# Three-block graph network with relational, mean and edge-feature message passing

A Trainium2 kernel in raw Bass, and a series of changes to it. Each change is traced through the code, then its result is given.

The kernel runs each engine as its own instruction stream and orders the streams with hand-counted semaphores. The first block multiplies node rows by three relation weights, stores them in `xr_d`, gathers one row per edge into the ring `G`, and sums the rows into PSUM with one-hot matmuls; it also builds the adjacency `AT`. The `NL1` loop runs `mean_layer`, which aggregates `X` through `AT` and splits each operand into a `HI` and a `LO` half so that three matmuls stand for one product. The `NL2` loop gathers rows again, sums them per destination, and applies two products with a normalisation between them. A last `mean_layer` feeds a gated output with a layer normalisation; `XS`, which holds the halves of `X`, reuses the bytes of `G`.

## The inputs

The reference program's inputs, by name, type and shape:

~~~text
x: float32 [625, 512]
src: int32 [10000]
dst: int32 [10000]
edge_type_3: int32 [10000]
edge_weight1: float32 [10000, 1]
node_type_3: int32 [625]
L0_gnn_W_rel: float32 [3, 512, 512]
L0_gnn_b_rel: float32 [3, 512]
L0_gnn_W_self: float32 [3, 512, 512]
L0_gnn_b_self: float32 [3, 512]
L1_gnn_W_l: float32 [3, 512, 512]
L1_gnn_W_r: float32 [3, 512, 512]
L1_gnn_b: float32 [3, 512]
L1_gnn_ln_g: float32 [3, 512]
L1_gnn_ln_b: float32 [3, 512]
L2_gnn_eps: float32 [4]
L2_gnn_We: float32 [4, 1, 512]
L2_gnn_be: float32 [4, 512]
L2_gnn_W1: float32 [4, 512, 512]
L2_gnn_b1: float32 [4, 512]
L2_gnn_gamma: float32 [4, 512]
L2_gnn_beta: float32 [4, 512]
L2_gnn_W2: float32 [4, 512, 512]
L2_gnn_b2: float32 [4, 512]
L3_gnn_W_l: float32 [512, 512]
L3_gnn_W_r: float32 [512, 512]
L3_gnn_b: float32 [512]
~~~

## The kernel

This version passes the check below. Parts that the changes do not touch are left out, as marked.

~~~python
from contextlib import ExitStack
import numpy as np
import concourse.bass as bass
from concourse import mybir
ALU = mybir.AluOpType
ACT = mybir.ActivationFunctionType
AX_X = mybir.AxisListType.X
F32 = mybir.dt.float32
F16 = mybir.dt.float16
BF16 = mybir.dt.bfloat16
F32R = mybir.dt.float32r
I32 = mybir.dt.int32
P = 128
N = 625
D = 512
E = 10000
NT = -(-N // P)
NP = NT * P
LAST = N - (NT - 1) * P
KT = D // P
HALF = NP // 2
EP = 125
EC = E // EP
RING = 12
GRP = 4
TE = -(-((E - NT) // P + NT) // RING) * RING
PASSES = TE // RING
PACK = 6
BITS = 3
BASE = 1 << BITS
OR = 6
ZR = 4
RECW = 5
HJOBS = ((0, 0), (1, 0), (0, 1), (1, 1), (2, 0), (2, 1), (3, 0), (3, 1))
HBANKS = (0, 1, 2, 3, 4, 7, 5, 6)
HI, LO = 0, 1
THREE = ((HI, HI), (HI, LO), (LO, HI))
LN_EPS = 1e-5
NREL = 3
TRJOBS = NT + 2
NL1 = 3
NL2 = 4
class Chain:
    def __init__(self, eng, sem):
        self.eng, self.sem, self.n, self.reg = eng, sem, 0, None
    def link(self, ins):
        self.n += 1
        ins.then_inc(self.sem, 1)
        self.eng.wait_ge(self.sem, self.n if self.reg is None else self.reg + self.n)
    def enter(self, reg_part):
        self.reg, self.start = reg_part, self.n
    def leave(self, per, times):
        assert self.n - self.start == per, (self.n - self.start, per)
        self.reg = None
        self.n = self.start + per * times
def build(nc, x, src, dst, etype, ew, ntype, weights, b_rel, b_self, b1_l1, ln_g, ln_b,
          eps, we, be, cols, b2, b3, out):
    rec_d = nc.dram_tensor("edge_records", (P * TE, 4), I32).ap()
    xr_d = nc.dram_tensor("rel_rows", (NREL * NP, D), F32).ap()
    xg_d = nc.dram_tensor("gine_rows", (NP, D), F32).ap()
    with ExitStack() as ctx:
        def sb(name, shape, dt=F32):
            return ctx.enter_context(nc.sbuf_tensor(name, shape, dt))
        def sem(name):
            return ctx.enter_context(nc.semaphore(name))
        B = sb("block_in", [P, NT, D])
        X = sb("x_cur", [P, NT, D])
        H = sb("work", [P, NT, D])
        XT = sb("xT", [P, 2, KT, NP], F32R)
        GT = sb("gT", [P, 2, KT, NP], F32R)
        HR = H[:, :, :].rearrange("p t d -> p (t d)").rearrange("p (k n) -> p k n", k=KT)
        AT = sb("adjT", [P, 2, NT, NP], F32R)
        AN = X
        AN_tail = sb("adj_tail", [P, NT, P])
        W = [sb(f"w{i}", [P, 2, KT, D], F32R) for i in range(2)]
        ROW = [sb(f"row{i}", [P, D]) for i in range(6)]
        Z = sb("edge_rows", [P, ZR, D])
        assert ZR == KT
        WS = [sb("w_stage", [P, KT, D]), Z]
        S = [sb(f"onehot_dst{i}", [P, P]) for i in range(ZR)]
        SB = [sb(f"onehot_dst_b{i}", [P, P], BF16) for i in range(OR)]
        OS = [sb(f"onehot_src{i}", [P, NP], BF16) for i in range(OR)]
        RS = sb("records", [P, TE, 4], I32)
# ... lines 84 to 89 left out
        REC = sb("rec_sb", [EP, EC, RECW], I32)
        PAD = RS
# ... lines 92 to 121 left out
        with ExitStack() as ring:
            G = [ring.enter_context(nc.sbuf_tensor(f"gathered{i}", [P, D], F32)) for i in range(RING)]
        XS = sb("x_parts", [P, 2, NT, D], F32R)
        ps = ctx.enter_context(nc.psum_tensor("ps", [P, 8, D], F32))
        ps_tail = ps[:, 5:7, :].rearrange("p a n -> p (a n)")
        def adj_part(part, a):
            bank = ps[:, 5 + a % 3, :]
            if a < NT:
                return AT[:, part, 0:KT, a * P:(a + 1) * P], bank.rearrange("p (c d) -> p c d", d=P)
            if a == NT:
                return AT[:, part, KT, 0:D], bank
            return AT[:, part, KT, D:NP], bank[:, 0:P]
        consts = sem("consts")
        tri0 = sem("tri0")
        edges_in = sem("edges_in")
        small_in = sem("small_in")
        x_in = sem("x_in")
        tail_clear = sem("tail_clear")
        pad_made = sem("pad_made")
        pad_out = sem("pad_out")
        ws_in = [sem(f"w_stage{i}_in") for i in range(2)]
        w_hi = sem("w_hi")
        w_split = sem("w_split")
        xs_hi = sem("xs_hi")
        xs_made = sem("xs_made")
        row_in = [sem(f"row{i}_in") for i in range(6)]
        dve = sem("dve_chain")
        dve_step = sem("dve_step")
        lcol_made = sem("lcol_made")
        tot_made = sem("tot_made")
        pre_made = sem("pre_made")
        pre_read = sem("pre_read")
        rec_made = sem("rec_made")
        scat = sem("scattered")
        sp_step = sem("sp_step")
        pool_step = sem("pool_step")
        rec_in = sem("rec_in")
        rec_ok = sem("rec_ok")
        bucket_made = sem("bucket_made")
        oh_made = sem("onehots_made")
        oh_used = sem("onehots_used")
        cnt_done = sem("counts_done")
        cnt_out = sem("counts_out")
        deg_made = sem("degrees_made")
        adj_scaled = sem("adj_scaled")
        adj_tr = sem("adj_tr")
        adj_hi = sem("adj_hi")
        adj_out = sem("adj_out")
        tr_done = sem("tr_done")
        tr_hi = sem("tr_hi")
        tr_out = sem("tr_out")
        prod_done = sem("prod_done")
        prod_out = sem("prod_out")
        xr_out = sem("xr_out")
        ring_free = sem("ring_free")
        gath = [sem(f"gath{i}") for i in range(RING)]
        s_made = sem("onehot_made")
        z_free = sem("z_free")
        z_made = sem("z_relu")
        acc_open = sem("acc_open")
        acc_done = sem("acc_done")
        x_made = sem("x_made")
        b_made = sem("b_made")
        ln_var = sem("ln_var")
        ln_sd = sem("ln_sd")
        agg_done = sem("agg_done")
        agg_hi = sem("agg_hi")
        agg_out = sem("agg_out")
        we_ok = sem("we_ok")
        xp_made = sem("xp_made")
        xg_out = sem("xg_out")
        g_made = sem("g_made")
# ... lines 194 to 208 left out
        def _(sp):
            def w_load(j):
                sp.dma_start(WS[j % 2][:, :, :], weights[j].rearrange("(k p) n -> p k n", p=P))\
                    .then_inc(ws_in[j % 2], 16)
            def w_load_of(l, j):
                sp.dma_start(WS[j % 2][:, :, :],
                             weights[bass.ds(2 * l + j, 1), :, :].rearrange("o (k p) n -> p (o k) n", p=P))\
                    .then_inc(ws_in[j % 2], 16)
            def row_load(i, r):
                sp.dma_start(ROW[i][:, :], r.broadcast_to([P, D])).then_inc(row_in[i], 16)
            for t, d in ((e_dst, dst), (e_src, src), (e_typ, etype), (e_w, ew)):
                sp.dma_start(t[:, :], d).then_inc(edges_in, 16)
# ... lines 221 to 226 left out
            sp.dma_start(nti[:, :], ntype).then_inc(small_in, 16)
            sp.dma_start(eps1[:, :], eps.broadcast_to([P, NL2])).then_inc(small_in, 16)
            sp.dma_start(colt[:, :, :, :], cols).then_inc(small_in, 16)
            sp.wait_ge(pad_made, 1)
# ... lines 231 to 251 left out
            with sp.Fori(0, NL1) as l:
                sp.wait_ge(x_made, l * NT + NT)
                sp.sem_inc(sp_step, 1)
                for i, r in ((0, b1_l1), (1, ln_g), (2, ln_b)):
                    sp.dma_start(ROW[i][:, :], r[bass.ds(l, 1), :].broadcast_to([P, D])).then_inc(row_in[i], 16)
                for j in (0, 1):
                    sp.wait_ge(w_split, 2 * l + 7 + j)
# ... lines 259 to 262 left out
            with sp.Fori(0, NL2) as l:
                for n in range(NT):
                    sp.wait_ge(xp_made, l * NT + n + 1)
                    sp.dma_start(xg_d[n * P:(n + 1) * P, :], H[:, n, :]).then_inc(xg_out, 16)
                sp.dma_start(ROW[5][:, :], b2[bass.ds(l, 1), :].broadcast_to([P, D])).then_inc(row_in[5], 16)
                sp.dma_start(ROW[4][:, :], be[bass.ds(l + 1, 1), :].broadcast_to([P, D])).then_inc(row_in[4], 16)
                sp.wait_ge(we_ok, l + 1)
                sp.sem_inc(sp_step, 1)
                sp.dma_start(ROW[3][:, :], we[bass.ds(l + 1, 1), :].broadcast_to([P, D])).then_inc(row_in[3], 16)
                sp.wait_ge(w_split, 2 * l + 13)
                sp.sem_inc(sp_step, 1)
# ... lines 274 to 282 left out
            sp.wait_ge(o_out, 16 * NT)
            sp.wait_ge(row_in[3], 16 * (NL2 + 2))
            sp.wait_ge(row_in[4], 16 * (NL2 + 2))
        @block.gpsimd
        def _(gp):
            gp.memset(tri[:, :], 1.0).then_inc(tri0, 1)
            gp.memset(ident[:, :], 0.0).then_inc(tri0, 1)
            gp.memset(ones[:, :], 1.0).then_inc(consts, 1)
            gp.wait_ge(tri0, 2)
            gp.affine_select(out=tri[:, :], in_=tri[:, :], compare_op=ALU.is_gt, fill=0.0, base=0,
                             pattern=[[1, P]], channel_multiplier=-1).then_inc(consts, 1)
            gp.affine_select(out=ident[:, :], in_=ident[:, :], compare_op=ALU.not_equal, fill=1.0, base=0,
                             pattern=[[-1, P]], channel_multiplier=1).then_inc(consts, 1)
            gp.iota(iota_f[:, :], [[1, P]], base=0, channel_multiplier=0,
                    allow_small_or_imprecise_dtypes=True).then_inc(consts, 1)
            gp.iota(iota_h[:, :], [[1, NP]], base=0, channel_multiplier=0,
                    allow_small_or_imprecise_dtypes=True).then_inc(consts, 1)
            gp.iota(iota_t[:, :], [[1, TE]], base=0, channel_multiplier=0,
                    allow_small_or_imprecise_dtypes=True).then_inc(consts, 1)
            gp.wait_ge(pad_out, 16)
            gp.wait_ge(rec_made, 1)
            for c in range(EC):
                gp.indirect_dma_start(rec_d, bass.IndirectOffsetOnAxis(ap=REC[:, c, 4:5], axis=0),
                                      REC[:, c, 0:4], None).then_inc(scat, 16)
            def gather(table, column, used):
                for t in range(TE):
                    if t % GRP == 0:
                        gp.wait_ge(ring_free, used + t + GRP)
                        gp.sem_inc(pool_step, 1)
                    gp.indirect_dma_start(G[t % RING][:, :], None, table,
                                          bass.IndirectOffsetOnAxis(ap=RS[:, t, column:column + 1], axis=0))\
                        .then_inc(gath[t % RING], 16)
            gp.sem_inc(ring_free, RING)
            gp.wait_ge(rec_in, 16)
            gp.wait_ge(xr_out, 16 * NREL * NT)
            gather(xr_d, 1, 0)
            with gp.Fori(0, NL2) as l:
                gp.wait_ge(xg_out, (l + 1) * (16 * NT))
                gp.sem_inc(pool_step, 1)
                gather(xg_d, 0, l * TE + TE)
        @block.tensor
        def _(pe):
            def transposes(bank, rows, n=None):
                for k in range(KT):
                    mm = pe.transpose(ps[:, bank, k * P:(k + 1) * P], rows[:, k * P:(k + 1) * P], ident[:, :])
                mm.then_inc(tr_done, 1)
            def natural(bank, lt, w, n, first=True, last=True):
                for k in range(KT):
                    for a, b in THREE:
                        mm = pe.matmul(ps[:, bank, :], lt[:, a, k, n * P:(n + 1) * P], w[:, b, k, :],
                                       start=first and k == 0 and (a, b) == THREE[0],
                                       stop=last and k == KT - 1 and (a, b) == THREE[-1])
                return mm
            def zeros(bank, open_):
                return pe.matmul(ps[:, bank, :], zero[:, 0:P], zero[:, :], start=open_, stop=not open_)
            def buckets(i, k):
                word = pe.value_load(packed[0:1, bass.ds(i * (RING // PACK) + k // PACK, 1)],
                                     min_val=0, max_val=BASE ** PACK - 1)
                return [pe.snap((word >> (BITS * m)) & (BASE - 1), min_val=0, max_val=NT - 1) for m in range(PACK)]
            pe.wait_ge(consts, 6)
            pe.wait_ge(tot_made, 1)
            tot = run[:, :, EC - 1]
            pe.matmul(ps[:, 7, 0:NT], tri[:, :], tot, start=True, stop=True)
            pe.matmul(ps[:, 7, NT:2 * NT], ones[:, :], tot, start=True, stop=True).then_inc(pre_made, 1)
            pe.wait_ge(x_in, 16 * NT)
            for n in range(NT):
# ... lines 349 to 363 left out
            with pe.Fori(0, PASSES) as i:
                for k in range(RING):
# ... lines 366 to 372 left out
                    pe.matmul(ps_tail[:, bass.ds(b * P, P)], SB[k % OR][:, :], OS[k % OR][:, D:NP],
                              start=False, stop=False, skip_group_check=True).then_inc(oh_used, 1)
            for b in range(7):
                mm = zeros(b, False)
# ... lines 377 to 380 left out
            with pe.Fori(0, PASSES) as i:
                for k in range(RING):
# ... lines 383 to 389 left out
                    pe.matmul(ps[:, b, :], S[k % ZR][:, :], G[k][:, :],
                              start=False, stop=False, skip_group_check=True).then_inc(ring_free, 1)
            for b in range(NT):
                zeros(b, False).then_inc(acc_done, 1)
            for a in range(TRJOBS):
                if a < NT:
# ... lines 396 to 405 left out
            def mean_layer(l, last_x, wcount):
                for n in range(NT):
                    pe.wait_ge(x_made, last_x + n + 1)
                    transposes((2 + n) % 5, X[:, n, :])
                for a in range(2 * KT):
                    f, hf = divmod(a, 2)
                    if a == 0:
                        pe.wait_ge(adj_out, TRJOBS)
                    if a >= 3:
                        pe.wait_ge(tr_out, wcount["tr"] + a - 2)
                    for n in range(NT):
                        if a == 0:
                            pe.wait_ge(xs_made, wcount["xs"] + n + 1)
                        for p, q in THREE:
                            mm = pe.matmul(ps[:, (5, 6, 7, 2, 3, 4, 0, 1)[a], 0:HALF],
                                           XS[:, p, n, f * P:(f + 1) * P],
                                           AT[:, q, n, hf * HALF:(hf + 1) * HALF],
                                           start=n == 0 and (p, q) == THREE[0],
                                           stop=n == NT - 1 and (p, q) == THREE[-1])
                    mm.then_inc(agg_done, 1)
                pe.wait_ge(tr_out, wcount["tr"] + NT)
                for n in range(NT):
                    if n == 0:
                        pe.wait_ge(agg_out, wcount["agg"] + 3)
                        pe.wait_ge(w_split, wcount["w"] + 1)
                    if n == 3:
                        pe.wait_ge(agg_out, wcount["agg"] + 2 * KT)
                    natural((5, 6, 7, 0, 1)[n], XT, W[0], n, last=False)
                    if n == 0:
                        pe.wait_ge(agg_out, wcount["agg"] + 2 * KT)
                        pe.wait_ge(w_split, wcount["w"] + 2)
                    natural((5, 6, 7, 0, 1)[n], GT, W[1], n, first=False).then_inc(prod_done, 1)
            with pe.Fori(0, NL1) as l:
                mean_layer(l, l * NT, {"tr": l * NT + NT, "agg": l * (2 * KT), "w": l * 2 + 6, "xs": l * NT})
            T2 = NT + NL1 * NT
            X2 = NT + NL1 * NT + NT
            with pe.Fori(0, NL2) as l:
# ... lines 443 to 445 left out
                with pe.Fori(0, PASSES) as i:
                    for k in range(RING):
# ... lines 448 to 453 left out
                        pe.matmul(ps[:, b, :], S[k % ZR][:, :], Z[:, k % ZR, :],
                                  start=False, stop=False, skip_group_check=True).then_inc(z_free, 1)
                for b in range(NT):
                    zeros(b, False).then_inc(acc_done, 1)
                for n in range(NT):
                    pe.wait_ge(g_made, l * NT + n + 1)
                    if n >= 3:
                        pe.wait_ge(tr_out, l * NT + T2 + n - 2)
                    transposes(5 + n % 3, H[:, n, :])
                pe.wait_ge(w_split, l * 2 + 13)
                for a, (o, hf) in enumerate(HJOBS):
                    if a == 0:
                        pe.wait_ge(tr_out, l * NT + T2 + 3)
                    if a == 2:
                        pe.wait_ge(tr_out, l * NT + T2 + NT)
                    for k in range(KT):
                        for p, q in THREE:
                            mm = pe.matmul(ps[:, HBANKS[a], 0:HALF],
                                           W[0][:, p, k, o * P:(o + 1) * P],
                                           GT[:, q, k, hf * HALF:(hf + 1) * HALF],
                                           start=k == 0 and (p, q) == THREE[0],
                                           stop=k == KT - 1 and (p, q) == THREE[-1])
                    mm.then_inc(ht_done, 1)
                pe.wait_ge(w_split, l * 2 + 14)
                pe.wait_ge(ht_raw, l * (2 * KT) + NT)
                for k in range(KT):
                    pe.wait_ge(ht_out, l * KT + k + 1)
                    for n in range(NT):
                        for p, q in THREE:
                            mm = pe.matmul(ps[:, n, :], XT[:, p, k, n * P:(n + 1) * P], W[1][:, q, k, :],
                                           start=k == 0 and (p, q) == THREE[0],
                                           stop=k == KT - 1 and (p, q) == THREE[-1])
                        if k == KT - 1:
                            mm.then_inc(prod_done, 1)
            mean_layer(NL1, X2 + NL2 * NT,
                       {"tr": T2 + NL2 * NT, "agg": NL1 * 2 * KT, "w": 20, "xs": NT + NL1 * NT})
        @block.scalar
        def _(act):
            def tr_evac(bank, to, n, count):
                act.wait_ge(tr_done, count)
                nc.scalar.copy(to[:, HI, :, n * P:(n + 1) * P],
                               ps[:, bank, :].rearrange("p (k m) -> p k m", k=KT)).then_inc(tr_hi, 1)
            def w_high(j, landed, done):
                act.wait_ge(ws_in[j % 2], landed)
                if done is not None:
                    act.wait_ge(prod_done, done)
                for k in range(KT):
                    ins = nc.scalar.copy(W[j % 2][:, HI, k, :], WS[j % 2][:, k, :])
                ins.then_inc(w_hi, 1)
            def x_high(n, count):
                act.wait_ge(x_made, count)
                nc.scalar.copy(XS[:, HI, n, :], X[:, n, :]).then_inc(xs_hi, 1)
            def root(count, n):
                act.wait_ge(ln_var, count)
                nc.scalar.activation(sd[:, n:n + 1], mv[:, n, 1:2], ACT.Sqrt, bias=epst[:, 0:1])\
                    .then_inc(ln_sd, 1)
# ... lines 510 to 521 left out
            for n in range(NT):
                nc.scalar.activation(AN[:, n, :], AN[:, n, :], ACT.Identity, scale=rstd[:, n:n + 1])
                nc.scalar.activation(AN_tail[:, n, :], AN_tail[:, n, :], ACT.Identity, scale=rstd[:, n:n + 1])\
                    .then_inc(adj_scaled, 1)
            def block_end(ln_before, x_before, parts, adj=False):
                for n in range(NT if not adj else TRJOBS):
                    if adj:
                        act.wait_ge(adj_tr, n + 1)
                        to, of = adj_part(HI, n)
                        nc.scalar.copy(to, of).then_inc(adj_hi, 1)
                    if n < NT:
                        root(ln_before + n + 1, n)
                for n in range(NT):
                    if parts:
                        x_high(n, x_before + n + 1)
                    act.wait_ge(x_made, x_before + n + 1)
                    nc.scalar.copy(B[:, n, :], X[:, n, :]).then_inc(b_made, 1)
            block_end(0, 0, True, True)
            def mean_layer(tr, agg, landed, done):
                for n in range(NT):
                    tr_evac((2 + n) % 5, XT, n, tr + n + 1)
                w_high(0, landed, done)
                w_high(1, landed, None)
                for a in range(2 * KT):
                    f, hf = divmod(a, 2)
                    act.wait_ge(agg_done, agg + a + 1)
                    nc.scalar.copy(GT[:, HI, f, hf * HALF:(hf + 1) * HALF],
                                   ps[:, (5, 6, 7, 2, 3, 4, 0, 1)[a], 0:HALF]).then_inc(agg_hi, 1)
# ... lines 550 to 557 left out
            with act.Fori(0, NL2) as l:
                act.wait_ge(row_in[3], l * 16 + 32)
                act.wait_ge(x_made, l * NT + X2)
                nc.scalar.copy(we_psum, ROW[3][:, :]).then_inc(we_ok, 1)
                w_high(0, l * 16 + 112, l * NT + (2 * NREL + NL1) * NT)
                w_high(1, l * 16 + 112, None)
# ... lines 564 to 569 left out
                def root_h(o):
                    act.wait_ge(bn_var, l * KT + o + 1)
                    nc.scalar.activation(sd[:, o:o + 1], mv[:, o, 1:2], ACT.Sqrt, bias=epst[:, 0:1])\
                        .then_inc(bn_sd, 1)
                def h_high(o):
                    act.wait_ge(ht_norm, l * KT + o + 1)
                    nc.scalar.activation(XT[:, HI, o, :], HR[:, o, :], ACT.Relu).then_inc(ht_hi, 1)
                act.wait_ge(lcol_made, l + 1)
                for a, (o, hf) in enumerate(HJOBS):
# ... lines 579 to 596 left out
        def _(v):
# ... lines 598 to 625 left out
            link(v.tensor_tensor_scan(base[:, 1, :], base[:, 0, :], base[:, 3, :], 0.0, ALU.add, ALU.add))
            link(v.tensor_tensor(base[:, 2, :], base[:, 1, :], base[:, 0, :], ALU.subtract))
            link(v.tensor_scalar(base[:, 2, :], base[:, 2, :], float(P), -1.0, ALU.mult, ALU.add))
            ins = v.tensor_tensor(base[:, 3, :], base[:, 2, :], ps[:, 7, 0:NT], ALU.add)
            link(ins)
            v.sem_inc(pre_read, 1)
            for b in range(NT):
                ins = v.scalar_tensor_tensor(out=run[:, b, :], in0=run[:, b, :], scalar=base[0:EP, 3, b:b + 1],
# ... lines 634 to 637 left out
            v.tensor_scalar(ti2[:, :], ti[:, :], P - 1, None, ALU.bitwise_and)
            link(v.tensor_scalar(ti[:, :], ti[:, :], 7, None, ALU.arith_shift_right))
            v.scalar_tensor_tensor(out=REC[:, :, 4], in0=ti2[:, :], scalar=float(TE), in1=ti[:, :],
                                   op0=ALU.mult, op1=ALU.add).then_inc(rec_made, 1)
            def tr_low(bank, to, n, count):
                v.wait_ge(tr_hi, count)
                v.tensor_tensor(to[:, LO, :, n * P:(n + 1) * P], ps[:, bank, :].rearrange("p (k m) -> p k m", k=KT),
                                to[:, HI, :, n * P:(n + 1) * P].bitcast(F32), ALU.subtract).then_inc(tr_out, 1)
            def w_low(j, count):
                v.wait_ge(w_hi, count)
                v.tensor_tensor(W[j % 2][:, LO, :, :], WS[j % 2][:, :, :], W[j % 2][:, HI, :, :].bitcast(F32),
                                ALU.subtract).then_inc(w_split, 1)
            def x_low(n, count):
                v.wait_ge(xs_hi, count)
                v.tensor_tensor(XS[:, LO, n, :], X[:, n, :], XS[:, HI, n, :].bitcast(F32),
                                ALU.subtract).then_inc(xs_made, 1)
            for n in range(NT):
                tr_low(n, XT, n, n + 1)
            w_low(0, 1)
            v.wait_ge(consts, 6)
            link(v.tensor_scalar(tf[:, 0, :], iota_t[:, :], base[0:1, 1, 0:1], None, ALU.is_ge))
            for b in range(1, NT - 1):
                link(v.scalar_tensor_tensor(out=tf[:, b % 2, :], in0=iota_t[:, :], scalar=base[0:1, 1, b:b + 1],
                                            in1=tf[:, 1 - b % 2, :], op0=ALU.is_ge, op1=ALU.add))
            of_tile = tf[:, (NT - 2) % 2, :].rearrange("o (g m) -> o g m", m=PACK)
            word = tf[:, 1 - (NT - 2) % 2, 0:TE // PACK]
            link(v.tensor_copy(word, of_tile[:, :, 0]))
            for m in range(1, PACK):
# ... lines 666 to 672 left out
            for t in range(NREL):
                v.wait_ge(row_in[3 + t], 16)
            for q in range(NREL * NT):
                r, n = divmod(q, NT)
                if n == 0:
                    w_low(r + 1, r + 2)
                v.wait_ge(prod_done, q + 1)
                v.wait_ge(row_in[r], 16)
                to = G[q][:, :] if q < RING else X[:, q - RING, :]
                v.tensor_tensor(to, ps[:, (5 + q) % 8, :], ROW[r][:, :], ALU.add).then_inc(prod_out, 1)
                if r == 0:
                    link(v.tensor_scalar(H[:, n, :], ROW[3][:, :], mask[:, 0, n:n + 1], None, ALU.mult))
# ... lines 685 to 712 left out
            def adj_low(a):
                v.wait_ge(adj_hi, a + 1)
                to, of = adj_part(LO, a)
                v.tensor_tensor(to, of, adj_part(HI, a)[0].bitcast(F32), ALU.subtract).then_inc(adj_out, 1)
            v.sem_inc(z_free, ZR)
            with v.Fori(0, PASSES) as i:
# ... lines 719 to 722 left out
            def stats(rows, n):
                link(v.bn_stats(st[:, n, 0, :], rows))
                v.sem_inc(dve_step, 1)
                v.bn_aggr(mv[:, n, :], st[:, n, 0, :]).then_inc(ln_var, 1)
            def normed(to, rows, n, ln_count):
                v.wait_ge(ln_sd, ln_count)
                link(v.reciprocal(rstd[:, n:n + 1], sd[:, n:n + 1]))
                return v.tensor_scalar(to, rows, mv[:, n, 0:1], rstd[:, n:n + 1], ALU.subtract, ALU.mult)
            for n in range(NT):
                v.wait_ge(acc_done, n + 1)
                link(v.tensor_tensor(H[:, n, :], ps[:, n, :], H[:, n, :], ALU.add))
                link(v.scalar_tensor_tensor(out=H[:, n, :], in0=H[:, n, :], scalar=0.0, in1=B[:, n, :],
                                            op0=ALU.max, op1=ALU.add))
                stats(H[:, n, :], n)
                adj_low(n)
            for n in range(NT):
                v.wait_ge(adj_tr, n + 1)
                normed(X[:, n, :], H[:, n, :], n, n + 1).then_inc(x_made, 1)
                if n < TRJOBS - NT:
                    adj_low(NT + n)
                if n:
                    x_low(n - 1, n)
            x_low(NT - 1, NT)
            def mean_parts(tr, agg, w):
                for n in range(NT):
                    tr_low((2 + n) % 5, XT, n, tr + n + 1)
                w_low(0, w + 1)
                w_low(1, w + 2)
                for a in range(2 * KT):
                    f, hf = divmod(a, 2)
                    v.wait_ge(agg_hi, agg + a + 1)
                    v.tensor_tensor(GT[:, LO, f, hf * HALF:(hf + 1) * HALF],
                                    ps[:, (5, 6, 7, 2, 3, 4, 0, 1)[a], 0:HALF],
                                    GT[:, HI, f, hf * HALF:(hf + 1) * HALF].bitcast(F32),
                                    ALU.subtract).then_inc(agg_out, 1)
            def block_end(ln_before):
                for n in range(NT):
                    link(v.tensor_tensor(H[:, n, :], X[:, n, :], B[:, n, :], ALU.add))
                    stats(H[:, n, :], n)
                for n in range(NT):
                    normed(X[:, n, :], H[:, n, :], n, ln_before + n + 1).then_inc(x_made, 1)
            v.wait_ge(b_made, NT)
            PER1 = 6 * NT
            with v.Fori(0, NL1) as l:
                chain.enter(l * PER1)
                mean_parts(l * NT + NT, l * (2 * KT), l * 2 + 6)
                for n in range(NT):
                    v.wait_ge(prod_done, l * NT + 2 * NREL * NT + n + 1)
                    if n == 0:
                        for i in range(3):
                            v.wait_ge(row_in[i], l * 16 + 32)
                    link(v.tensor_tensor(H[:, n, :], ps[:, (5, 6, 7, 0, 1)[n], :], ROW[0][:, :], ALU.add))
                    stats(H[:, n, :], n)
                    link(normed(H[:, n, :], H[:, n, :], n, l * NT + NT + n + 1))
                    link(v.tensor_tensor(H[:, n, :], H[:, n, :], ROW[1][:, :], ALU.mult))
                    link(v.tensor_tensor(H[:, n, :], H[:, n, :], ROW[2][:, :], ALU.add))
                    ins = v.scalar_tensor_tensor(out=X[:, n, :], in0=H[:, n, :], scalar=0.0, in1=X[:, n, :],
                                                 op0=ALU.max, op1=ALU.add)
                    ins.then_inc(x_made, 1)
                    if n:
                        x_low(n - 1, l * NT + NT + n)
                x_low(NT - 1, l * NT + NT + NT)
                chain.leave(PER1, NL1)
            block_end(NT + NL1 * NT)
            v.wait_ge(row_in[4], 32)
            X2 = NT + NL1 * NT + NT
            T2 = NT + NL1 * NT
            for n in range(NT):
                v.wait_ge(x_made, X2 - NT + n + 1)
                v.tensor_tensor(H[:, n, :], X[:, n, :], ROW[4][:, :], ALU.add).then_inc(xp_made, 1)
            v.wait_ge(b_made, 2 * NT)
            PER2 = 6 * KT + NT
            with v.Fori(0, NL2) as l:
                chain.enter(l * PER2)
                v.tensor_copy(lcol[:, :, :], colt[:, :, bass.ds(l, 1), :].rearrange("p a o k -> p a (o k)"))\
                    .then_inc(lcol_made, 1)
                v.wait_ge(we_ok, l + 1)
                v.sem_inc(dve_step, 1)
                w_low(0, l * 2 + 13)
                w_low(1, l * 2 + 14)
                v.wait_ge(w_split, l * 2 + 14)
                v.sem_inc(dve_step, 1)
                with v.Fori(0, PASSES) as i:
                    for k in range(RING):
                        v.wait_ge(z_free, (l * PASSES + i) * RING + k + 1)
# ... lines 808 to 814 left out
                def g(n):
                    v.wait_ge(acc_done, l * NT + NT + n + 1)
                    v.scalar_tensor_tensor(out=H[:, n, :], in0=X[:, n, :], scalar=eps1[:, bass.ds(l, 1)],
                                           in1=ps[:, n, :], op0=ALU.mult, op1=ALU.add).then_inc(g_made, 1)
# ... lines 819 to 823 left out
                def h_stats(o, hf):
                    v.wait_ge(ht_raw, l * (2 * KT) + HJOBS.index((o, hf)) + 1)
                    link(v.bn_stats(st[:, o, hf, :], HR[:, o, 0:HALF] if hf == 0 else HR[:, o, HALF:N]))
                def h_norm(o):
                    v.wait_ge(bn_sd, l * KT + o + 1)
                    link(v.reciprocal(rstd[:, o:o + 1], sd[:, o:o + 1]))
                    link(v.tensor_tensor(sc[:, 0, o:o + 1], rstd[:, o:o + 1], lcol[:, 1, o:o + 1], ALU.mult))
                    link(v.tensor_tensor(msc[:, o:o + 1], mv[:, o, 0:1], sc[:, 0, o:o + 1], ALU.mult))
                    link(v.tensor_tensor(sc[:, 1, o:o + 1], lcol[:, 2, o:o + 1], msc[:, o:o + 1], ALU.subtract))
                    v.tensor_scalar(HR[:, o, :], HR[:, o, :], sc[:, 0, o:o + 1], sc[:, 1, o:o + 1], ALU.mult,
                                    ALU.add).then_inc(ht_norm, 1)
                def h_low(o):
                    v.wait_ge(ht_hi, l * KT + o + 1)
                    v.scalar_tensor_tensor(out=XT[:, LO, o, :], in0=HR[:, o, :], scalar=0.0,
                                           in1=XT[:, HI, o, :].bitcast(F32), op0=ALU.max,
                                           op1=ALU.subtract).then_inc(ht_out, 1)
                for o in range(KT):
                    h_stats(o, 0)
                    if o:
                        h_norm(o - 1)
                    h_stats(o, 1)
                    v.sem_inc(dve_step, 1)
                    v.bn_aggr(mv[:, o, :], st[:, o, :, :].rearrange("p a s -> p (a s)")).then_inc(bn_var, 1)
                    if o:
                        h_low(o - 1)
                h_norm(KT - 1)
                h_low(KT - 1)
                v.wait_ge(row_in[5], l * 16 + 32)
                v.wait_ge(row_in[4], l * 16 + 48)
                for n in range(NT):
                    v.wait_ge(prod_done, l * NT + (2 * NREL + NL1) * NT + n + 1)
                    link(v.tensor_tensor(X[:, n, :], ps[:, n, :], ROW[5][:, :], ALU.add))
                    v.scalar_tensor_tensor(out=H[:, n, :], in0=X[:, n, :], scalar=0.0, in1=ROW[4][:, :],
                                           op0=ALU.max, op1=ALU.add).then_inc(xp_made, 1)
                chain.leave(PER2, NL2)
            v.wait_ge(x_made, X2 + NL2 * NT)
            block_end(NT + NL1 * NT + NT)
            for n in range(NT):
                x_low(n, NT + NL1 * NT + n + 1)
            mean_parts(T2 + NL2 * NT, NL1 * 2 * KT, 20)
            v.wait_ge(row_in[0], 16 * (NL1 + 2))
            v.wait_ge(b_made, 3 * NT)
            PR3 = (2 * NREL + NL1 + NL2) * NT
            for n in range(NT):
                v.wait_ge(prod_done, PR3 + n + 1)
                v.tensor_tensor(H[:, n, :], ps[:, (5, 6, 7, 0, 1)[n], :], ROW[0][:, :], ALU.add).then_inc(sg_in, 1)
                v.wait_ge(sg_out, n + 1)
                link(v.tensor_tensor(X[:, n, :], X[:, n, :], H[:, n, :], ALU.mult))
                link(v.tensor_tensor(X[:, n, :], X[:, n, :], B[:, n, :], ALU.add))
                stats(X[:, n, :], n)
            for n in range(NT):
                normed(H[:, n, :], X[:, n, :], n, NT + NL1 * NT + NT + NT + n + 1).then_inc(o_made, 1)
def kernel(**inputs):
    import concourse.bacc as _bacc
    from concourse.bass_utils import run_bass_kernel_spmd as _run
    a = {k: np.asarray(v) for k, v in inputs.items()}
    nodes = np.pad(a["node_type_3"], (0, NP - N)).reshape(NT, P).T
    cols = np.stack([a["L2_gnn_" + c].reshape(NL2, KT, P).transpose(2, 0, 1) for c in ("b1", "gamma", "beta")],
                    axis=1)
    again = lambda r: np.concatenate([r, r[:1]])
    pairs = [(a["L1_gnn_W_r"][i].T, a["L1_gnn_W_l"][i].T) for i in range(NL1)]
    pairs += [(a["L2_gnn_W1"][i], a["L2_gnn_W2"][i]) for i in range(NL2)]
    pairs += [(a["L3_gnn_W_r"], a["L3_gnn_W_l"])]
# ... lines 887 to 898 left out
    for name, v in given.items():
        arrays[f"in_{name}"] = np.ascontiguousarray(v)
        args.append(nc.dram_tensor(f"in_{name}", v.shape, mybir.dt.from_np(v.dtype), kind="ExternalInput").ap())
    args.append(nc.dram_tensor("out_0", (N, D), F32, kind="ExternalOutput").ap())
# ... lines 903 to 905 left out
~~~

## The check

Each version is built for the chip and then run in the instruction-level simulator with its race detector on. The run must end, and the outputs must be finite and agree with the reference within bounds. A version can fail by a data race (a PSUM bank conflict among them), a semaphore race, a deadlock, NaN or inf, wrong values, a read of memory that it has not written, or a refusal by the build. The simulator fills memory that was never written with NaN and refuses most reads of bytes that still belong to an earlier tile.

## Change 1, to the kernel above

~~~diff
--- before.py
+++ after.py
@@ -316,10 +316,21 @@
             gp.wait_ge(rec_in, 16)
             gp.wait_ge(xr_out, 16 * NREL * NT)
             gather(xr_d, 1, 0)
+            def x_lows(count):
+                for n in range(NT):
+                    gp.wait_ge(xs_hi, count + n + 1)
+                    gp.sem_inc(pool_step, 1)
+                    gp.tensor_tensor(XS[:, LO, n, :], X[:, n, :], XS[:, HI, n, :].bitcast(F32),
+                                     ALU.subtract).then_inc(xs_made, 1)
+            x_lows(0)
+            with gp.Fori(0, NL1) as l:
+                x_lows(l * NT + NT)
+            gp.wait_ge(xs_made, NT + NL1 * NT)
             with gp.Fori(0, NL2) as l:
                 gp.wait_ge(xg_out, (l + 1) * (16 * NT))
                 gp.sem_inc(pool_step, 1)
                 gather(xg_d, 0, l * TE + TE)
+            x_lows(NT + NL1 * NT)
         @block.tensor
         def _(pe):
             def transposes(bank, rows, n=None):
@@ -647,10 +658,6 @@
                 v.wait_ge(w_hi, count)
                 v.tensor_tensor(W[j % 2][:, LO, :, :], WS[j % 2][:, :, :], W[j % 2][:, HI, :, :].bitcast(F32),
                                 ALU.subtract).then_inc(w_split, 1)
-            def x_low(n, count):
-                v.wait_ge(xs_hi, count)
-                v.tensor_tensor(XS[:, LO, n, :], X[:, n, :], XS[:, HI, n, :].bitcast(F32),
-                                ALU.subtract).then_inc(xs_made, 1)
             for n in range(NT):
                 tr_low(n, XT, n, n + 1)
             w_low(0, 1)
@@ -740,9 +747,6 @@
                 normed(X[:, n, :], H[:, n, :], n, n + 1).then_inc(x_made, 1)
                 if n < TRJOBS - NT:
                     adj_low(NT + n)
-                if n:
-                    x_low(n - 1, n)
-            x_low(NT - 1, NT)
             def mean_parts(tr, agg, w):
                 for n in range(NT):
                     tr_low((2 + n) % 5, XT, n, tr + n + 1)
@@ -779,9 +783,6 @@
                     ins = v.scalar_tensor_tensor(out=X[:, n, :], in0=H[:, n, :], scalar=0.0, in1=X[:, n, :],
                                                  op0=ALU.max, op1=ALU.add)
                     ins.then_inc(x_made, 1)
-                    if n:
-                        x_low(n - 1, l * NT + NT + n)
-                x_low(NT - 1, l * NT + NT + NT)
                 chain.leave(PER1, NL1)
             block_end(NT + NL1 * NT)
             v.wait_ge(row_in[4], 32)
@@ -858,8 +859,6 @@
                 chain.leave(PER2, NL2)
             v.wait_ge(x_made, X2 + NL2 * NT)
             block_end(NT + NL1 * NT + NT)
-            for n in range(NT):
-                x_low(n, NT + NL1 * NT + n + 1)
             mean_parts(T2 + NL2 * NT, NL1 * 2 * KT, 20)
             v.wait_ge(row_in[0], 16 * (NL1 + 2))
             v.wait_ge(b_made, 3 * NT)
~~~

The change moves the subtraction that fills the `LO` half of `XS` from the vector engine's `x_low` to a new gpsimd helper, `x_lows`. Two things are to be checked: whether gathers into `G` and the `x_lows` writes of `XS`, which share bytes, stay ordered, and whether `block_end` after the `NL1` loop writes `X` only once `x_lows` has read it.

`XS` is allocated after the `ring` stack closes and so lies on `G`. `x_lows(0)` waits on `xs_hi`, which `x_high` raises after `x_made`; the first block's `normed` calls follow all five waits on `acc_done`, whose `zeros` follow the matmuls that read `G`. Later `gp.wait_ge(xs_made, NT + NL1 * NT)` waits for 20, so no gather of the `NL2` loop starts before 20 tiles are made. This place holds.

Trip `l` of `x_lows` raises `xs_made` to `l * 5 + 10`. The `NL1` trips of `mean_layer` wait for counts up to 5, 10 and 15, and `prod_done` carries that to the vector writes of `X` inside the loop. Counts 16 to 20 get no vector wait: `block_end` waits on its chain and on `ln_sd`, which scalar's `root` raises. Its `normed` therefore overwrites `X` unordered with gpsimd's reads, a data race.

The final `mean_layer` waits for 21 to 25, so no product uses those `LO` tiles and a chip's output would not change; the detector refuses the write regardless.

Verdict: it fails with a data race.

Result: the version failed with a data race.

~~~text
RaceCondition: Single-core race (core 0)
WRITE(x_cur) without proper synchronization with prior op READ(x_cur) which is Pool instruction #193, but this WRITE is only synchronized with Pool instructions through #192.
Prior Instruction I-823 :  PL TensorTensor out=[dt.float32r@x_parts_set+2560:[[5120, 128], [1, 512]]] in=[dt.float32@x_cur_set:[[2560, 128], [1, 512]], dt.float32@x_parts_set:[[5120, 128], [1, 512]]] op=AluOpType.subtract  update:S[xs_made]++1
[cut]
~~~

## Change 2, to the kernel above

~~~diff
--- before.py
+++ after.py
@@ -316,10 +316,21 @@
             gp.wait_ge(rec_in, 16)
             gp.wait_ge(xr_out, 16 * NREL * NT)
             gather(xr_d, 1, 0)
+            def x_lows(count):
+                for n in range(NT):
+                    gp.wait_ge(xs_hi, count + n + 1)
+                    gp.sem_inc(pool_step, 1)
+                    gp.tensor_tensor(XS[:, LO, n, :], X[:, n, :], XS[:, HI, n, :].bitcast(F32),
+                                     ALU.subtract).then_inc(xs_made, 1)
+            x_lows(0)
+            with gp.Fori(0, NL1) as l:
+                x_lows(l * NT + NT)
+            gp.wait_ge(xs_made, NT + NL1 * NT)
             with gp.Fori(0, NL2) as l:
                 gp.wait_ge(xg_out, (l + 1) * (16 * NT))
                 gp.sem_inc(pool_step, 1)
                 gather(xg_d, 0, l * TE + TE)
+            x_lows(NT + NL1 * NT)
         @block.tensor
         def _(pe):
             def transposes(bank, rows, n=None):
@@ -647,10 +658,6 @@
                 v.wait_ge(w_hi, count)
                 v.tensor_tensor(W[j % 2][:, LO, :, :], WS[j % 2][:, :, :], W[j % 2][:, HI, :, :].bitcast(F32),
                                 ALU.subtract).then_inc(w_split, 1)
-            def x_low(n, count):
-                v.wait_ge(xs_hi, count)
-                v.tensor_tensor(XS[:, LO, n, :], X[:, n, :], XS[:, HI, n, :].bitcast(F32),
-                                ALU.subtract).then_inc(xs_made, 1)
             for n in range(NT):
                 tr_low(n, XT, n, n + 1)
             w_low(0, 1)
@@ -740,9 +747,6 @@
                 normed(X[:, n, :], H[:, n, :], n, n + 1).then_inc(x_made, 1)
                 if n < TRJOBS - NT:
                     adj_low(NT + n)
-                if n:
-                    x_low(n - 1, n)
-            x_low(NT - 1, NT)
             def mean_parts(tr, agg, w):
                 for n in range(NT):
                     tr_low((2 + n) % 5, XT, n, tr + n + 1)
@@ -779,10 +783,8 @@
                     ins = v.scalar_tensor_tensor(out=X[:, n, :], in0=H[:, n, :], scalar=0.0, in1=X[:, n, :],
                                                  op0=ALU.max, op1=ALU.add)
                     ins.then_inc(x_made, 1)
-                    if n:
-                        x_low(n - 1, l * NT + NT + n)
-                x_low(NT - 1, l * NT + NT + NT)
                 chain.leave(PER1, NL1)
+            v.wait_ge(xs_made, NT + NL1 * NT)
             block_end(NT + NL1 * NT)
             v.wait_ge(row_in[4], 32)
             X2 = NT + NL1 * NT + NT
@@ -858,8 +860,6 @@
                 chain.leave(PER2, NL2)
             v.wait_ge(x_made, X2 + NL2 * NT)
             block_end(NT + NL1 * NT + NT)
-            for n in range(NT):
-                x_low(n, NT + NL1 * NT + n + 1)
             mean_parts(T2 + NL2 * NT, NL1 * 2 * KT, 20)
             v.wait_ge(row_in[0], 16 * (NL1 + 2))
             v.wait_ge(b_made, 3 * NT)
~~~

The change moves the `LO` subtraction for `XS` from the vector engine to gpsimd's `x_lows`, and makes the vector engine wait on `xs_made` after the `NL1` loop. Two things are to be checked: whether every later vector write of `X` follows the `x_lows` read of that tile, and whether `XS` and `G`, which share bytes, are each overwritten only after their readers finish.

In `NL1` trip `l` the vector writes of `X` wait on `prod_done`. PE raises it after aggregation matmuls that waited on `xs_made` up to `l * 5 + 5`, and matmuls complete in program order (the Trainium skill, "TensorE: Matmul & The Clock Gate"). The previous pass of `x_lows` has then read its tiles, and PE has read those halves of `XS` before the `x_made` that leads to their refill. Trip 2 raises `xs_made` to 20, and `v.wait_ge(xs_made, NT + NL1 * NT)` waits for 20 before `block_end` rewrites `X`. The last five make 21 to 25, which the final `mean_layer` awaits before the `prod_done` that admits the closing multiply into `X`. Each write follows its reads.

`x_lows(0)` needs `xs_hi`, hence `x_made`, hence five `acc_done`, which follow PE's reads of `G`. The `NL2` gathers follow gpsimd's own wait for 20 and `xg_out`; that stems from an `X` made after every `NL1` `prod_done`, so PE has finished with `XS`. The last `x_lows` needs `xs_hi` 21, raised after `x_made`, and vector reaches that `X` behind `acc_done` of every `NL2` trip, when the gathered rows are summed. Both overwrites are ordered.

Verdict: it passes the check.

Result: the version passed the check.

## Change 3, on top of change 2

This one passes the check and is taken as given; later changes start from it.

~~~diff
--- before.py
+++ after.py
@@ -658,6 +658,10 @@
                 v.wait_ge(w_hi, count)
                 v.tensor_tensor(W[j % 2][:, LO, :, :], WS[j % 2][:, :, :], W[j % 2][:, HI, :, :].bitcast(F32),
                                 ALU.subtract).then_inc(w_split, 1)
+            def x_low(n, count):
+                v.wait_ge(xs_hi, count)
+                v.tensor_tensor(XS[:, LO, n, :], X[:, n, :], XS[:, HI, n, :].bitcast(F32),
+                                ALU.subtract).then_inc(xs_made, 1)
             for n in range(NT):
                 tr_low(n, XT, n, n + 1)
             w_low(0, 1)
~~~

## Change 4, on top of change 3

~~~diff
--- before.py
+++ after.py
@@ -330,7 +330,6 @@
                 gp.wait_ge(xg_out, (l + 1) * (16 * NT))
                 gp.sem_inc(pool_step, 1)
                 gather(xg_d, 0, l * TE + TE)
-            x_lows(NT + NL1 * NT)
         @block.tensor
         def _(pe):
             def transposes(bank, rows, n=None):
@@ -751,6 +750,9 @@
                 normed(X[:, n, :], H[:, n, :], n, n + 1).then_inc(x_made, 1)
                 if n < TRJOBS - NT:
                     adj_low(NT + n)
+                if n:
+                    x_low(n - 1, n)
+            x_low(NT - 1, NT)
             def mean_parts(tr, agg, w):
                 for n in range(NT):
                     tr_low((2 + n) % 5, XT, n, tr + n + 1)
@@ -787,8 +789,10 @@
                     ins = v.scalar_tensor_tensor(out=X[:, n, :], in0=H[:, n, :], scalar=0.0, in1=X[:, n, :],
                                                  op0=ALU.max, op1=ALU.add)
                     ins.then_inc(x_made, 1)
+                    if n:
+                        x_low(n - 1, l * NT + NT + n)
+                x_low(NT - 1, l * NT + NT + NT)
                 chain.leave(PER1, NL1)
-            v.wait_ge(xs_made, NT + NL1 * NT)
             block_end(NT + NL1 * NT)
             v.wait_ge(row_in[4], 32)
             X2 = NT + NL1 * NT + NT
~~~

The change adds vector `x_low` calls for the first block and the `NL1` loop, and removes gpsimd's last `x_lows` call and the vector wait on `xs_made`. Two things are to be checked: whether each `LO` tile of `XS` has one writer per pass, with `xs_made` counting as its waiters expect, and whether the final `mean_layer` reads `LO` tiles made from its own `X`.

Scalar's `x_high` raises `xs_hi` once per tile. In the first block gpsimd's `x_lows(0)` waits for `n + 1` and writes `XS[:, LO, n, :]`; the added `x_low(n - 1, n)` runs one tile behind, so for each tile vector waits for the same count as gpsimd and writes the same bytes. Neither waits for the other, and engines synchronise only through semaphores (the Trainium skill, "Trainium Architecture — The Big Picture"). One increment releases both, so from the first tile on two engines write the same bytes unordered: a data race. The two differences agree in value, but each tile now raises `xs_made` twice, ten per pass where `mean_layer` waits for five, so five increments no longer mean five tiles.

Four passes bring `xs_made` to 40, while the final `mean_layer` waits for 21 to 25. The diff removes `x_lows(NT + NL1 * NT)` and adds no vector call after the last `block_end`, so the `LO` bytes hold what the `NL2` gathers left in `G`. This second fault lies behind the whole `NL2` loop; the race in the first block is met first.

Verdict: it fails with a data race.

Result: the version failed with a data race.

~~~text
RaceCondition: Single-core race (core 0)
WRITE(x_parts) without proper synchronization with prior op WRITE(x_parts) which is DVE instruction #400, but this WRITE is only synchronized with DVE instructions through #395.
Prior Instruction I-4420 : DVE TensorTensor wait:S[xs_hi]>=1 out=[dt.float32r@x_parts_set+2560:[[5120, 128], [1, 512]]] in=[dt.float32@x_cur_set:[[2560, 128], [1, 512]], dt.float32@x_parts_set:[[5120, 128], [1, 512]]] op=AluOpType.subtract  update:S[xs_made]++1
Current Instruction I-799 :  PL TensorTensor out=[dt.float32r@x_parts_set+2560:[[5120, 128], [1, 512]]] in=[dt.float32@x_cur_set:[[2560, 128], [1, 512]], dt.float32@x_parts_set:[[5120, 128], [1, 512]]] op=AluOpType.subtract  update:S[xs_made]++1
~~~
